# A change to a kernel

A Trainium2 kernel in raw Bass. Each change is traced through the code before it is run; then its result is given, and at the end why.

## The inputs

From the reference program:

~~~python
kernel_name = 'mk_conv_seq_d1_conv_nhwc768_r4_406329'
_drawn_inputs = setup_inputs
def setup_inputs(seed: int=0):
    np.random.seed(seed)
    _w = jnp.asarray
    def _rec_inputs():
        import jax
        import jax.numpy as jnp
        _gk = jax.random.key(seed)
        x = -0.0002221 + 1 * jax.random.normal(jax.random.fold_in(_gk, 1), (8, 16, 16, 192), jnp.float32)
        return x
    x = _rec_inputs()
    def _L0_conv_setup():
        import jax, jax.numpy as jnp
        import numpy as np
        B, H, W, C = (8, 16, 16, 192)
        HEADS = 12
        KD = C // HEADS
        WS = 14
        MLP_DIM = 768
        EPS = 1e-06
        def layer_norm(x, g, b):
            mu = jnp.mean(x, axis=-1, keepdims=True)
            var = jnp.var(x, axis=-1, keepdims=True)
            return (x - mu) * jax.lax.rsqrt(var + EPS) * g + b
        key = jax.random.key(seed)
        ks = jax.random.split(key, 10)
        s = 0.02
        return {'x': jax.random.normal(ks[0], (B, H, W, C), jnp.float32), 'ln1_g': jnp.ones((C,), jnp.float32), 'ln1_b': jnp.zeros((C,), jnp.float32), 'qkv_w': jax.random.normal(ks[1], (C, 3 * C), jnp.float32) * s, 'qkv_b': jnp.zeros((3 * C,), jnp.float32), 'proj_w': jax.random.normal(ks[2], (C, C), jnp.float32) * s, 'proj_b': jnp.zeros((C,), jnp.float32), 'rel_h': jax.random.normal(ks[3], (2 * WS - 1, KD), jnp.float32) * s, 'rel_w': jax.random.normal(ks[4], (2 * WS - 1, KD), jnp.float32) * s, 'ln2_g': jnp.ones((C,), jnp.float32), 'ln2_b': jnp.zeros((C,), jnp.float32), 'mlp_w1': jax.random.normal(ks[5], (C, MLP_DIM), jnp.float32) * s, 'mlp_b1': jnp.zeros((MLP_DIM,), jnp.float32), 'mlp_w2': jax.random.normal(ks[6], (MLP_DIM, C), jnp.float32) * s, 'mlp_b2': jnp.zeros((C,), jnp.float32)}
    _L0_conv_all = _L0_conv_setup()
    _L0_conv_in = {k: v for k, v in _L0_conv_all.items() if k in ('ln1_g', 'ln1_b', 'qkv_w', 'qkv_b', 'proj_w', 'proj_b', 'rel_h', 'rel_w', 'ln2_g', 'ln2_b', 'mlp_w1', 'mlp_b1', 'mlp_w2', 'mlp_b2')}
    del _L0_conv_all
    return {'x': x, 'L0_conv_ln1_g': _L0_conv_in['ln1_g'], 'L0_conv_ln1_b': _L0_conv_in['ln1_b'], 'L0_conv_qkv_w': _L0_conv_in['qkv_w'], 'L0_conv_qkv_b': _L0_conv_in['qkv_b'], 'L0_conv_proj_w': _L0_conv_in['proj_w'], 'L0_conv_proj_b': _L0_conv_in['proj_b'], 'L0_conv_rel_h': _L0_conv_in['rel_h'], 'L0_conv_rel_w': _L0_conv_in['rel_w'], 'L0_conv_ln2_g': _L0_conv_in['ln2_g'], 'L0_conv_ln2_b': _L0_conv_in['ln2_b'], 'L0_conv_mlp_w1': _L0_conv_in['mlp_w1'], 'L0_conv_mlp_b1': _L0_conv_in['mlp_b1'], 'L0_conv_mlp_w2': _L0_conv_in['mlp_w2'], 'L0_conv_mlp_b2': _L0_conv_in['mlp_b2']}
def setup_inputs(seed=0):
    import zlib
    import numpy as np
    out = dict(_drawn_inputs(seed))
    spreads = {'L0_conv_ln1_g': (1.0, 0.6),
     'L0_conv_ln1_b': (0.0, 0.8),
     'L0_conv_qkv_b': (0.0, 0.283),
     'L0_conv_proj_b': (0.0, 0.1),
     'L0_conv_ln2_g': (1.0, 0.6),
     'L0_conv_ln2_b': (0.0, 0.8),
     'L0_conv_mlp_b1': (0.0, 0.279),
     'L0_conv_mlp_b2': (0.0, 0.1)}
    factors = {'L0_conv_qkv_w': 6.735, 'L0_conv_rel_h': 8.0, 'L0_conv_rel_w': 8.0}
    for name, (base, spread) in spreads.items():
        noise = np.random.default_rng([zlib.crc32(name.encode()), seed]).standard_normal(out[name].shape)
        drawn = base * np.exp(spread * noise) if base else spread * noise
        out[name] = jnp.asarray(drawn.astype(out[name].dtype))
    for name, factor in factors.items():
        out[name] = (out[name] * factor).astype(out[name].dtype)
    return out
~~~

## The kernel

This version passes the check below. Parts that the changes do not touch are left out, as marked.

~~~python
from contextlib import ExitStack
import concourse.bass as bass
from concourse import mybir
F32 = mybir.dt.float32
F32R = mybir.dt.float32r
ACT = mybir.ActivationFunctionType
ALU = mybir.AluOpType
AX = mybir.AxisListType
B, H, W, C = 8, 16, 16, 192
HEADS = 12
KD = C // HEADS
WS = 14
MLP = 768
EPS = 1e-6
NIMG = H * W
T = B * NIMG
P = 128
NT = T // P
CHUNK = 512
NCH = T // CHUNK
WIN = WS * WS
HALF = WIN // 2
SIDE = WS * (W - WS)
REST = NIMG - WIN
MAIN = B * WIN
PAIR = 2 * REST
NP = B // 2
PADS = T
KCOLS = T + WIN
R_BIAS = 3 * KD
R_MASK = R_BIAS + 4 * WS
ROWS = P
R_MAX = ROWS - 2
MASKED = -1.0e30
A8 = 8
VD = KD + 1
QUAD = 2 * WIN + PAIR
RING = 3
LEAD = 3
def natural(ap, img0, n):
    return ap[:, img0 * NIMG:(img0 + n) * NIMG].rearrange("p (i h w) -> p i h w", i=n, h=H)
def images_of(group):
    first = 4 * (group % 2) + group // 2
    return first, first + 2
def rest(ap):
    return ap[:, MAIN:T].rearrange("p (i t) -> p i t", i=B)
def window_attention_block(nc, x, qkv_w, proj_w, mlp_w1, mlp_w2, vectors, rows, rel, kconst, qconst, selector,
# ... lines 48 to 50 left out
    with ExitStack() as ctx:
        base = -(-nc.sbuf_base // 32) * 32
        def room(at, *tensors):
            placed = []
            for name, shape, *dt in tensors:
                placed.append(nc.alloc_sbuf_tensor_at(name, shape, dt[0] if dt else F32, offset=at))
                n = 4
                for k in shape[1:]:
                    n *= k
                at += -(-n // 32) * 32
            assert at <= nc.sbuf_usable_end, (at, nc.sbuf_usable_end)
            return at, placed
        def sem(name):
            return ctx.enter_context(nc.semaphore(name))
        ps = ctx.enter_context(nc.psum_tensor("ps", [P, 8, 512], F32))
# ... lines 66 to 73 left out
            ("kop0", [ROWS, KCOLS], F32R), ("kop1", [ROWS, KCOLS], F32R))
        split, (hl0, hl1, hl2, bias8, bias4) = room(
            end, ("hl0", [P, 2, T]), ("hl1", [P, 2, KCOLS]), ("hl2", [P, 2, KCOLS]), ("bias8", [P, 2, 2, T]),
            ("bias4", [P, 2, T]))
        hl = (hl0, hl1, hl2)
        hi, lo = [a[:, 0] for a in hl], [a[:, 1] for a in hl]
        bias = (bias8[:, 0], bias8[:, 1], bias4)
        late, (xres, xn2, h2h, h2l, h2s, b1, gl, w10, w10h, w10l, w11, w11s, w11l, w2t, wp0, wp1, on0, rb,
               sel_in, sel) = room(
            end, ("xres", [P, NT, C]), ("xn2", [P, NT, C]), ("h2h", [P, 2, CHUNK], F32R), ("h2l", [P, 2, CHUNK], F32R),
            ("h2s", [P, 2, CHUNK], F32R), ("b1", [P, 6]), ("gl", [P, 2, 6, CHUNK]), ("w10", [P, MLP]),
            ("w10h", [P, MLP], F32R), ("w10l", [P, MLP], F32R),
            ("w11", [P, MLP]), ("w11s", [P, MLP], F32R), ("w11l", [C - P, MLP], F32R), ("w2t", [P, 6, C]),
            ("wp0", [P, C]), ("wp1", [C - P, C]), ("on0", [P, T]), ("rb", [P, 2, C]),
            ("sel_in", [2 * A8, 2, P]), ("sel", [2 * A8, 2, P], F32R))
        assert late <= split
        gl_at = end + 2 * 4 * NT * C + 3 * 8 * CHUNK + 32
        _, (ht0, ht1, xf0, xf2, xf1, wq0, wq1, relc, reld8, wpe0, wpe1, vb, reld4) = room(
            split, ("ht0", [P, T]), ("ht1", [C - P, T]), ("xf0", [P, T]), ("xf2", [P, T]),
            ("xf1", [P, T]), ("wq0", [P, 3 * C]), ("wq1", [C - P, 3 * C]), ("relc", [P, 2, 2 * WS - 1]),
            ("reld8", [P, 2, 2 * WS - 1, A8]), ("wpe0", [P, C]), ("wpe1", [C - P, C]), ("vb", [P, 2, P]),
            ("reld4", [P, 2, 2 * WS - 1, HEADS - A8]))
        den_parts = kst.rearrange("p (g l c) -> p g l c", g=4, l=2)
        xt = bias8[:, 0].rearrange("p l t -> p (l t)")[:, 0:NT * C].rearrange("p (t c) -> p t c", t=NT)
        htw = (bias4[:, 0], bias4[:, 1])
        _, (qop2, kop2, ppad, osb, prest, ot0, pm) = room(
            split, ("qop2", [ROWS, T], F32R), ("kop2", [ROWS, KCOLS], F32R), ("ppad", [P, 2, B * REST]),
            ("osb", [P, 2, QUAD]), ("prest", [PAIR, B * REST]), ("ot0", [P, T]), ("pm", [P, 4, 2, 2 * WIN]))
        _, (on1,) = room(split, ("on1", [C - P, T]))
        rd = nc.alloc_sbuf_tensor_at("rd", [2 * A8, 2, T], F32R, offset=gl_at)
        ot1 = nc.alloc_sbuf_tensor_at("ot1", [C - P, T], F32, offset=gl_at + 2 * 4 * T)
        qop, kop = (qop0, qop1, qop2), (kop0, kop1, kop2)
        xf = (xf0, xf1, xf2)
        s = {n: sem(n) for n in (
            "w_in", "rel_in", "x0_in", "x1_in", "x2_in", "x3_in", "kst_in", "bs_ready", "var_ready",
            "std_ready", "rstd_ready", "xn_ready", "tp_done", "ht0_ready", "ht1_ready", "proj_done", "xf_ready",
            "hi_ready", "lo_ready", "bias_done", "bhi_ready", "blo_ready", "v_done", "v_ready", "op_in",
            "op_in1", "op_in2", "s_done", "max_ready", "mt_done", "shift_ready", "shift_in", "shift_in1",
            "st_done", "exp_done", "pv_done", "osb_ready", "o_in", "o_in1", "late_in", "rden_ready", "bc_done",
            "on_ready", "pr_done", "pr8_done", "x2_ready", "st2_var", "st2_std", "st2_rstd", "xn2_ready",
            "tp2_done", "h2h_ready", "h2l_ready", "w1_split", "m1_done", "gl_ready", "m2_done", "y_ready",
            "y_out", "chain_dve", "xpb_ready", "parts_ready", "rest_shift_in", "rest_shift_in1", "last_out_in",
            "vec_in", "wpe_in", "vshift_ready", "vshift_done", "rest_hi_ready", "vb_ready", "rb_ready",
            "sel_ready", "b1_done", "b1_ready", "w1_high", "last_den_in", "hidden_in", "res_ready",
            "rd0_in", "rd1_in", "xb2_ready", "pads_ready", "c0_in", "c1_in", "c2_in", "reld_ready", "htw_ready",
            "xn_early", "v_zero", "p_zero", "low_in", "low_in1", "low_in2",
        )}
        op_in = [s["op_in"], s["op_in1"], s["op_in2"]]
        rest_shift_in = [s["rest_shift_in"], s["rest_shift_in1"]]
        low_in = [s["low_in"], s["low_in1"], s["low_in2"]]
        shift_in = [s["shift_in"], s["shift_in1"]]
        o_in = [s["o_in"], s["o_in1"]]
        const_in = [s["c0_in"], s["c1_in"], s["c2_in"]]
        x_in = [s["x0_in"], s["x1_in"], s["x2_in"], s["x3_in"]]
        G1A, B1A, G1B, B1B, G2A, B2A, G2B, B2B = range(8)
        BQKV = 8
        BM1 = 11
        SCL = 17
        BV = 20
        def place(h):
            if h < A8:
                return (0, KD * h), (1, KD * h)
            return (2, KD * (h - A8)), (2, 64 + KD * (h - A8))
# ... lines 137 to 141 left out
            def places(part):
                main = bias[min(kind, 2)][r0:r1, part]
                r = rest(main)
                main = main[:, 0:MAIN].rearrange("p (i h w) -> p i h w", i=B, h=WS)
                side = r[:, :, 0:SIDE].rearrange("p i (h w) -> p i h w", h=WS)
                low = r[:, :, SIDE:REST].rearrange("p i (h w) -> p i h w", w=W)
                if kind % 2 == 0:
                    main, side, low = (a.rearrange("p i h w -> p h i w") for a in (main, side, low))
                    return main[:, 4 * b:4 * b + n], side[:, 4 * b:4 * b + n], low
                main, side, low = (a.rearrange("p i h w -> p w i h") for a in (main, side, low))
                return main[:, 4 * b:4 * b + n], low[:, 4 * b:4 * b + 4], side
# ... lines 153 to 157 left out
        def score_bank(n):
            return (n + (n > 1) + (n > 9)) % 2
        REST_MAX_BANK, MAIN_MAX_BANK = 0, 1
        VALUE_BANKS = (2, 3, 6, 7)
        def spread_bank(j):
            return (1 + j) % 2
        def rest_views(tile_, src):
            o, n = rest(tile_), natural(src, 0, B)
            return ((o[:, :, 0:SIDE].rearrange("p i (h w) -> p i h w", h=WS), n[:, :, 0:WS, WS:W]),
                    (o[:, :, SIDE:REST].rearrange("p i (h w) -> p i h w", w=W), n[:, :, WS:H, :]))
        def output_rows(h):
            dst, r0 = (ot0, KD * h) if h < A8 else (ot1, KD * (h - A8))
            return [(den[32 * (h % 4):32 * (h % 4) + 32, h // 4], osb[KD:P:32, h % 2])] + [
                (dst[r0:r0 + KD, QUAD * j:QUAD * (j + 1)], osb[32 * j:32 * j + KD, h % 2]) for j in range(4)]
        def low_biases_loaded(h):
            return 32 * len(range(h, A8 - 1, -RING))
        def operands_loaded(h):
            return 16 * sum(5 if n < A8 else 6 for n in range(h % RING, h + 1, RING))
        N_LATE, N_HIDDEN = 6 * 16, 5 * 16
        block = ctx.enter_context(nc.Block())
        @block.sync
        def _(sp):
            def load_x(c):
                sp.dma_start(xt[:, 4 * c:4 * c + 4], x_tiles[:, 4 * c:4 * c + 4, :]).then_inc(x_in[c], 16)
            load_x(0)
            sp.dma_start(ident[:], ident_in).then_inc(s["vec_in"], 16)
            sp.dma_start(vec[:], vectors).then_inc(s["vec_in"], 16)
            load_x(1)
            for wt, r0, r1 in ((wq0, 0, P), (wq1, P, C)):
# ... lines 187 to 194 left out
            def lay_constants(slot):
                k, q = kop[slot].bitcast(F32), qop[slot].bitcast(F32)
                for dst, n, c0, w in ((0, B, 0, WIN), (MAIN, NP, WIN, PAIR), (PADS, 1, WIN + PAIR, WIN)):
                    sp.dma_start(k[R_BIAS:ROWS, dst:dst + n * w].rearrange("p (i t) -> p i t", i=n),
                                 kst[R_BIAS:ROWS, c0:c0 + w].unsqueeze(1).to_broadcast([ROWS - R_BIAS, n, w])
                                 ).then_inc(const_in[slot], 16)
                for dst, c0, w in ((0, 0, 2 * WIN), (MAIN, 2 * WIN, PAIR)):
                    sp.dma_start(q[R_MASK:ROWS, dst:dst + NP * w].rearrange("p (i t) -> p i t", i=NP),
                                 kst[0:ROWS - R_MASK, c0:c0 + w].unsqueeze(1).to_broadcast([ROWS - R_MASK, NP, w])
                                 ).then_inc(const_in[slot], 16)
# ... lines 205 to 235 left out
            lay_constants(1)
            sp.dma_start(wpe0[:], proj_w[0:P]).then_inc(s["wpe_in"], 16)
            sp.dma_start(wpe1[:], proj_w[P:C]).then_inc(s["wpe_in"], 16)
            load_operands(0)
            load_operands(1)
            sp.wait_ge(s["bias_done"], 8)
            sp.wait_ge(s["htw_ready"], 2 * NCH + 4)
            lay_constants(2)
            load_operands(2)
            sp.wait_ge(s["vshift_ready"], 1)
            for h in range(HEADS):
                if h and h + 2 < HEADS:
                    load_operands(h + 2)
                if h == HEADS - 3:
                    for n in range(HEADS - RING, HEADS):
                        sp.wait_ge(op_in[n % RING], operands_loaded(n))
                        sp.wait_ge(low_in[n % RING], low_biases_loaded(n))
                    for dst, src in ((sel_in[:], selector), (rb[:, 0], rows[0:1, :].to_broadcast([P, C])),
                                     (rb[:, 1], rows[1:2, :].to_broadcast([P, C])), (wp0[:], proj_w[0:P]),
                                     (xres[:, 0:NT // 2], x_tiles[:, 0:NT // 2]), (xres[:, NT // 2:NT], x_tiles[:, NT // 2:NT])):
                        sp.dma_start(dst, src).then_inc(s["late_in"], 16)
                if h == HEADS - 2:
                    sp.wait_ge(s["rden_ready"], 2)
                    for k in range(2):
                        for l in range(2):
                            sp.dma_start(rd[A8 * l + 4 * k:A8 * l + 4 * (k + 1), 0].bitcast(F32),
                                         den_parts[:, k, l]).then_inc(s["rd0_in"], 16)
                    for dst, src in ((wp1[:], proj_w[P:C]), (w10[:], mlp_w1[0:P]), (w11[0:C - P], mlp_w1[P:C]),
                                     (w11[C - P:P], mlp_w1[P:C]), (w2t[:], mlp_w2.rearrange("(m p) c -> p m c", p=P))):
                        sp.dma_start(dst, src).then_inc(s["hidden_in"], 16)
            sp.wait_ge(s["osb_ready"], 2 * HEADS)
            for n, (dst, src) in enumerate(output_rows(HEADS - 1)):
                sp.dma_start(dst, src).then_inc(s["last_out_in"] if n else s["last_den_in"], 16)
            sp.wait_ge(s["rden_ready"], 3)
            for l in range(2):
                sp.dma_start(rd[4 * l:4 * (l + 1), 1].bitcast(F32), den_parts[:, 2, l]).then_inc(s["rd1_in"], 16)
            for t in range(0, NT, 2):
                sp.wait_ge(s["y_ready"], t // 2 + 1)
                sp.dma_start(out_tiles[:, t:t + 2], xn2[:, t:t + 2]).then_inc(s["y_out"], 16)
            sp.wait_ge(s["y_out"], 16 * (NT // 2))
        @block.gpsimd
        def _(pool):
            g = nc.gpsimd
            def normalise(c):
                pool.wait_ge(x_in[c], 16)
                pool.wait_ge(s["rstd_ready"], c + 1)
                for k in range(4):
                    t = 4 * c + k
                    g.tensor_scalar(xt[:, 4 * c + k], xt[:, 4 * c + k], rstd[:, t:t + 1], nmr[:, t:t + 1],
                                    ALU.mult, ALU.add).then_inc(s["xn_ready"], 1)
            def split_lo(m, c):
                pool.wait_ge(s["hi_ready"], 3 * c + m + 1)
                n = slice(2 * c * WIN, 2 * (c + 1) * WIN)
                g.tensor_tensor(lo[m][:, n].rearrange("p (i h w) -> p i h w", i=2, h=WS).bitcast(F32R),
                                natural(xf[m], 2 * c, 2)[:, :, 0:WS, 0:WS],
                                hi[m][:, n].rearrange("p (i h w) -> p i h w", i=2, h=WS),
                                ALU.subtract).then_inc(s["lo_ready"], 1)
            def relative_tables():
                pool.wait_ge(s["rel_in"], 16 * A8)
                for d, nh in ((reld8, A8), (reld4, HEADS - A8)):
                    g.tensor_tensor(d[:].rearrange("p a r j -> p (a r) j"),
                                    relc[:].rearrange("p a r -> p (a r)").unsqueeze(2).to_broadcast([P, 2 * (2 * WS - 1), nh]),
                                    vec[:, 24:24 + nh].unsqueeze(1).to_broadcast([P, 2 * (2 * WS - 1), nh]),
                                    ALU.mult).then_inc(s["reld_ready"], 1)
            for n, a_ in enumerate((v_main, v_pad)):
                g.memset(a_[3 * P // 4:], 0.0).then_inc(s["v_zero"], 1)
                pool.wait_ge(s["v_zero"], n + 1)
            normalise(2)
            normalise(3)
            relative_tables()
            for c in range(NCH):
                for m in range(3):
                    split_lo(m, c)
            pool.wait_ge(s["bs_ready"], 1)
            def pads(m, n):
                b_ = bs[:, m:m + 1].to_broadcast([P, WIN])
                g.tensor_copy(hi[m][:, PADS:KCOLS].bitcast(F32R), b_).then_inc(s["pads_ready"], 1)
                pool.wait_ge(s["pads_ready"], 2 * n + 1)
                g.tensor_tensor(lo[m][:, PADS:KCOLS].bitcast(F32R), b_, hi[m][:, PADS:KCOLS],
                                ALU.subtract).then_inc(s["pads_ready"], 1)
            pads(1, 0)
            pads(2, 1)
            pool.wait_ge(s["bias_done"], 8)
            pool.wait_ge(s["lo_ready"], 18)
            pool.wait_ge(s["pads_ready"], 4)
            g.memset(ppad[3 * P // 4:], 0.0).then_inc(s["p_zero"], 1)
            pool.wait_ge(s["v_done"], 10)
            pool.wait_ge(s["vshift_done"], 1)
            pool.wait_ge(s["p_zero"], 1)
            g.memset(pm[3 * P // 4:], 0.0).then_inc(s["p_zero"], 1)
            pool.wait_ge(s["p_zero"], 2)
            def store_heads_output(h):
                pool.wait_ge(s["osb_ready"], 2 * (h + 1))
                for dst, src in output_rows(h):
                    pool.dma_start(dst, src).then_inc(o_in[h % 2], 16)
            def load_low_biases(h):
                n = HEADS - A8
                pool.wait_ge(s["st_done"], 6 * (h - RING + 1))
                pool.wait_ge(s["blo_ready"], 16)
                for a_ in range(2):
                    r0 = 64 * a_ + h - A8
                    pool.dma_start(qop[h % RING].bitcast(F32)[R_BIAS + 2 * a_ + 1:R_MASK:4],
                                   bias4[r0:r0 + n * (WS - 1) + 1:n, 1]).then_inc(low_in[h % RING], 16)
            for h in range(HEADS - 2):
                if A8 <= h + RING < HEADS:
                    load_low_biases(h + RING)
                store_heads_output(h)
            pool.wait_ge(s["late_in"], N_LATE)
            g.tensor_tensor(rb[:, 0], rb[:, 0], vshift[:], ALU.add).then_inc(s["rb_ready"], 1)
            pool.wait_ge(s["rb_ready"], 1)
            for c in range(NCH):
                g.tensor_tensor(xres[:, 4 * c:4 * c + 4], xres[:, 4 * c:4 * c + 4],
                                rb[:, 0:1].to_broadcast([P, 4, C]), ALU.add).then_inc(s["xpb_ready"], 1)
            store_heads_output(HEADS - 2)
            for t in range(NT):
                if t % 4 == 0:
                    pool.wait_ge(s["st2_rstd"], t // 4 + 1)
                g.tensor_scalar(xn2[:, t], xres[:, t], rstd[:, t:t + 1], nmr[:, t:t + 1],
                                ALU.mult, ALU.add).then_inc(s["xn2_ready"], 1)
                if t % 4 == 3:
                    c = t // 4
                    pool.wait_ge(s["xn2_ready"], t + 1)
                    g.tensor_tensor(xres[:, 4 * c:4 * c + 4], xres[:, 4 * c:4 * c + 4],
                                    rb[:, 1:2].to_broadcast([P, 4, C]), ALU.add).then_inc(s["xb2_ready"], 1)
        @block.scalar
        def _(act):
            a = nc.scalar
            def std_of(c):
                act.wait_ge(s["var_ready"], c + 1)
                a.activation(std[:, 4 * c:4 * c + 4], var[:, 4 * c:4 * c + 4], ACT.Sqrt).then_inc(s["std_ready"], 1)
            def channels0(c):
                act.wait_ge(s["tp_done"], 2 * c + 1)
                a.activation(ht0[:, c * CHUNK:(c + 1) * CHUNK], ps[:, c % 2, :], ACT.Identity,
                             scale=vec[:, G1A:G1A + 1], bias=vec[:, B1A:B1A + 1]).then_inc(s["ht0_ready"], 1)
            def unit(m, c):
                u = 3 * c + m
                act.wait_ge(s["proj_done"], u + 1)
                a.activation(xf[m][:, c * CHUNK:(c + 1) * CHUNK], ps[:, 4 + u % 4, :], ACT.Identity,
                             scale=vec[:, SCL + m:SCL + m + 1], bias=bs[:, m:m + 1]).then_inc(s["xf_ready"], 1)
            act.wait_ge(s["vec_in"], 2 * 16)
            std_of(0)
# ... lines 377 to 390 left out
            def bias_hi(v):
                act.wait_ge(s["bias_done"], v + 1)
                for src, high, _ in bias_views(v):
                    o = a.copy(high.bitcast(F32R), src)
                o.then_inc(s["bhi_ready"], 1)
            for v in range(8):
                bias_hi(v)
            for u in range(10):
                act.wait_ge(s["v_done"], u + 1)
                if u == 0:
                    act.wait_ge(s["v_zero"], 2)
                n = HALF if u < 8 else PAIR
                src = ps[0:n, VALUE_BANKS[u % 4], 0:2 * C].rearrange("p (k h d) -> p k h d", k=2, h=HEADS)
# ... lines 404 to 411 left out
            def main_shifts(h):
                act.wait_ge(s["mt_done"], 2 * h + 1)
                if h >= 2:
                    act.wait_ge(shift_in[h % 2], 16 * (h // 2))
                a.copy(shift[:, h % 2].bitcast(F32R), ps[0:4 * B, MAIN_MAX_BANK, 0:HALF]).then_inc(s["shift_ready"], 1)
                act.wait_ge(s["shift_ready"], 2 * h + 1)
                act.dma_start(qop[h % RING].bitcast(F32)[R_MAX:ROWS, 0:MAIN], shift[:, h % 2]).then_inc(shift_in[h % 2], 16)
            def rest_shifts(h):
                act.wait_ge(s["mt_done"], 2 * h + 2)
                if h >= 2:
                    act.wait_ge(rest_shift_in[h % 2], 16 * (h // 2))
                a.copy(shift_rest[:, h % 2].bitcast(F32R), ps[0:2 * NP, REST_MAX_BANK, 0:PAIR]).then_inc(s["shift_ready"], 1)
                act.wait_ge(s["shift_ready"], 2 * h + 2)
                act.dma_start(qop[h % RING].bitcast(F32)[R_MAX:ROWS, MAIN:T], shift_rest[:, h % 2]).then_inc(rest_shift_in[h % 2], 16)
            def exp_group(h, gi):
                n = 6 * h + gi
                if n == 0:
                    act.wait_ge(s["p_zero"], 2)
                act.wait_ge(s["st_done"], n + 1)
                if h == 0 and gi == 0:
                    act.wait_ge(s["blo_ready"], 16)
                b0 = 2 + 2 * (n % 2)
                if gi < 4:
                    if h:
                        act.wait_ge(s["pv_done"], 4 * (h - 1) + gi // 2 + 1)
                    a.activation(pm[0:HALF, gi], ps[0:HALF, b0:b0 + 2, 0:2 * WIN], ACT.Exp).then_inc(s["exp_done"], 1)
                elif gi == 4:
                    if h:
                        act.wait_ge(s["pv_done"], 4 * h)
                    a.activation(ppad[0:HALF], ps[0:HALF, b0:b0 + 2, 0:B * REST], ACT.Exp).then_inc(s["exp_done"], 1)
                else:
                    a.activation(prest[:], ps[0:PAIR, b0, 0:B * REST], ACT.Exp).then_inc(s["exp_done"], 1)
            def main_output(h):
                if h >= 2:
                    act.wait_ge(o_in[h % 2], 5 * 16 * (h // 2))
                act.wait_ge(s["pv_done"], 4 * h + 2)
                a.copy(osb[:, h % 2, 0:2 * WIN], ps[:, 6, 0:2 * WIN]).then_inc(s["osb_ready"], 1)
            def rest_output(h):
                act.wait_ge(s["pv_done"], 4 * h + 4)
                a.copy(osb[:, h % 2, 2 * WIN:QUAD], ps[:, 7, 0:PAIR]).then_inc(s["osb_ready"], 1)
            main_shifts(0)
            for v in range(12, 16):
                bias_hi(v)
            rest_shifts(0)
            def hidden_weights_high():
                act.wait_ge(s["hidden_in"], N_HIDDEN)
                a.activation(w10h[:], w10[:], ACT.Identity, scale=vec[:, G2A:G2A + 1]).then_inc(s["w1_high"], 1)
                a.activation(w11s[:], w11[:], ACT.Identity, scale=vec[:, G2B:G2B + 1]).then_inc(s["w1_high"], 1)
            for h in range(HEADS):
# ... lines 461 to 472 left out
            def second_std(k):
                n = slice(4 * k, 4 * (k + 1))
                act.wait_ge(s["st2_var"], k + 1)
                a.activation(std[:, n], var[:, n], ACT.Sqrt).then_inc(s["st2_std"], 1)
            def second_channels(c):
                if c >= 2:
                    act.wait_ge(s["m1_done"], 6 * (c - 1))
                act.wait_ge(s["tp2_done"], 2 * c + 1)
                a.copy(h2h[:, c % 2], ps[:, 6 + c % 2, :]).then_inc(s["h2h_ready"], 1)
                act.wait_ge(s["tp2_done"], 2 * c + 2)
                a.copy(h2s[0:C - P, c % 2], ps[0:C - P, c % 2, :]).then_inc(s["h2h_ready"], 1)
# ... lines 484 to 499 left out
        def _(dve):
            v_ = nc.vector
            n_chain = [0]
            def after(ins):
                n_chain[0] += 1
                ins.then_inc(s["chain_dve"], 1)
                dve.wait_ge(s["chain_dve"], n_chain[0])
            def stats_of(src, tiles):
                for t in tiles:
                    o = v_.bn_stats(stats[:, t], src(t))
                after(o)
                for t in tiles:
                    o = v_.bn_aggr(mv[:, t], stats[:, t])
                after(o)
            def rstd_of(t0, t1):
                after(v_.reciprocal(rstd[:, t0:t1], std[:, t0:t1]))
                return v_.scalar_tensor_tensor(nmr[:, t0:t1], mv[:, t0:t1, 0], -1.0, rstd[:, t0:t1], ALU.mult, ALU.mult)
# ... lines 517 to 524 left out
            def early_stats(c):
                dve.wait_ge(x_in[c], 16)
                stats_of(lambda t: xt[:, t], range(4 * c, 4 * c + 4))
                v_.tensor_scalar(var[:, 4 * c:4 * c + 4], mv[:, 4 * c:4 * c + 4, 1], EPS, None,
                                 ALU.add).then_inc(s["var_ready"], 1)
            def early_rstd(c):
                dve.wait_ge(s["std_ready"], c + 1)
                rstd_of(4 * c, 4 * c + 4).then_inc(s["rstd_ready"], 1)
            def channels1(c):
                dve.wait_ge(s["tp_done"], 2 * c + 2)
                v_.tensor_scalar(ht1[:, c * CHUNK:(c + 1) * CHUNK], ps[0:64, 2 + c % 2, :], vec[0:64, G1B:G1B + 1],
                                 vec[0:64, B1B:B1B + 1], ALU.mult, ALU.add).then_inc(s["ht1_ready"], 1)
            def split_hi(m, c):
                dve.wait_ge(s["xf_ready"], 3 * c + m + 1)
                v_.tensor_copy(hi[m][:, 2 * c * WIN:2 * (c + 1) * WIN].rearrange("p (i h w) -> p i h w", i=2, h=WS).bitcast(F32R),
                               natural(xf[m], 2 * c, 2)[:, :, 0:WS, 0:WS]).then_inc(s["hi_ready"], 1)
            def window_order(c):
                dve.wait_ge(s["ht0_ready"], c + 1)
                dve.wait_ge(s["ht1_ready"], c + 1)
                for kc, (ht, r) in enumerate(((ht0, P), (ht1, C - P))):
                    v_.tensor_copy(htw[kc][0:r, 2 * c * WIN:2 * (c + 1) * WIN].rearrange("p (i h w) -> p i h w", i=2, h=WS),
                                   natural(ht, 2 * c, 2)[:, :, 0:WS, 0:WS]).then_inc(s["htw_ready"], 1)
                if c == NCH - 1:
                    for kc, (ht, r) in enumerate(((ht0, P), (ht1, C - P))):
                        for o, i in rest_views(htw[kc][0:r], ht):
                            v_.tensor_copy(o, i).then_inc(s["htw_ready"], 1)
            def normalise_early(c):
                dve.wait_ge(s["rstd_ready"], c + 1)
                for t in range(4 * c, 4 * c + 4):
                    v_.tensor_scalar(xt[:, t], xt[:, t], rstd[:, t:t + 1], nmr[:, t:t + 1],
                                     ALU.mult, ALU.add).then_inc(s["xn_early"], 1)
            early_stats(0)
            early_stats(1)
# ... lines 558 to 578 left out
            v_.tensor_copy(vb[:, 0], vec[:, BV:BV + 1].to_broadcast([P, P]))
            v_.tensor_copy(vb[:, 1], vec[:, BV + 1:BV + 2].to_broadcast([P, P])).then_inc(s["vb_ready"], 1)
            def bias_lo(v):
                dve.wait_ge(s["bhi_ready"], v + 1)
                if v == 8:
                    dve.wait_ge(s["v_done"], 10)
                for src, high, low in bias_views(v):
                    o = v_.tensor_tensor(low.bitcast(F32R), src, high, ALU.subtract)
                o.then_inc(s["blo_ready"], 1)
            for v in range(8):
                bias_lo(v)
            def maxima(h, n):
# ... lines 591 to 594 left out
                if n < B:
                    v_.tensor_reduce(nmax[0:HALF, h % 2, 2 * n:2 * n + 2],
                                     ps[0:HALF, bank, 0:2 * WIN].rearrange("p (t k) -> p t k", t=2),
                                     AX.X, ALU.max, negate=True).then_inc(s["max_ready"], 1)
                else:
                    p_ = 2 * B + n - B
                    v_.tensor_reduce(nmax[:, h % 2, p_:p_ + 1], ps[0:PAIR, bank, 0:PAIR + WIN],
                                     AX.X, ALU.max, negate=True).then_inc(s["max_ready"], 1)
            def maxima_parts(high, low, m, n_done):
                dve.wait_ge(s["max_ready"], n_done)
                after(v_.tensor_copy(high.bitcast(F32R), m))
                v_.tensor_tensor(low.bitcast(F32R), m, high, ALU.subtract).then_inc(s["parts_ready"], 1)
            def reciprocal_parts(k):
                after(v_.reciprocal(den[:, k], den[:, k]))
                high, low = den_parts[:, k, 0], den_parts[:, k, 1]
                after(v_.tensor_copy(high.bitcast(F32R), den[:, k]))
                v_.tensor_tensor(low.bitcast(F32R), den[:, k], high, ALU.subtract).then_inc(s["rden_ready"], 1)
# ... lines 612 to 631 left out
            def tokens_of(ap, j):
                n = natural(ap, 2 * j, 2)
                return n[:, :, 0:WS, 0:WS], n[:, :, 0:WS, WS:W], n[:, :, WS:H, :]
            def in_quadrant(ap):
                r = ap[:, 2 * WIN:QUAD].rearrange("p (i t) -> p i t", i=2)
                return (ap[:, 0:2 * WIN].rearrange("p (i h w) -> p i h w", i=2, h=WS),
                        r[:, :, 0:SIDE].rearrange("p i (h w) -> p i h w", h=WS),
                        r[:, :, SIDE:REST].rearrange("p i (h w) -> p i h w", w=W))
            def normalise(k, j):
                dst, src, n = ((on0, ot0, P), (on1, ot1, C - P))[k]
                dve.wait_ge(s["bc_done"], 4 * k + j + 1)
                for d, x1, x2 in zip(tokens_of(dst[0:n], j), in_quadrant(src[0:n, QUAD * j:QUAD * (j + 1)]),
                                     in_quadrant(ps[0:n, spread_bank(j), :])):
                    o = v_.tensor_tensor(d, x1, x2, ALU.mult)
                o.then_inc(s["on_ready"], 1)
            def residual_of_eight(u):
                dve.wait_ge(s["pr8_done"], u + 1)
                dve.wait_ge(s["xpb_ready"], u // 2 + 1)
                v_.tensor_tensor(xres[:, 2 * u:2 * u + 2], ps[:, u % 2, 0:2 * C].rearrange("p (k c) -> p k c", k=2),
                                 xres[:, 2 * u:2 * u + 2], ALU.add).then_inc(s["res_ready"], 1)
            dve.wait_ge(s["late_in"], N_LATE)
            v_.tensor_copy(sel[:], sel_in[:]).then_inc(s["sel_ready"], 1)
            for j in range(4):
                normalise(0, j)
            dve.wait_ge(s["w1_high"], 2)
            v_.scalar_tensor_tensor(w10l[:], w10[:], vec[:, G2A:G2A + 1], w10h[:], ALU.mult,
                                    ALU.subtract).then_inc(s["w1_split"], 1)
            v_.scalar_tensor_tensor(w11l[:], w11[0:C - P], vec[0:C - P, G2B:G2B + 1], w11s[0:C - P], ALU.mult,
                                    ALU.subtract).then_inc(s["w1_split"], 1)
            for u in range(NT // 2):
                residual_of_eight(u)
                if u == 5:
                    dve.wait_ge(o_in[0], 5 * 16 * HEADS // 2)
                    dve.wait_ge(o_in[1], 5 * 16 * (HEADS // 2 - 1))
                    dve.wait_ge(s["last_den_in"], 16)
                    reciprocal_parts(2)
            dve.wait_ge(s["b1_done"], 1)
            v_.tensor_tensor(b1[:], ps[:, 2, 0:6], vec[:, BM1:BM1 + 6], ALU.add).then_inc(s["b1_ready"], 1)
            dve.wait_ge(s["last_out_in"], 4 * 16)
            def residual(c):
# ... lines 672 to 686 left out
            def second_rstd(c):
                dve.wait_ge(s["st2_std"], c + 1)
                rstd_of(4 * c, 4 * (c + 1)).then_inc(s["st2_rstd"], 1)
# ... lines 690 to 697 left out
            def second_channels_lo(c):
                dve.wait_ge(s["h2h_ready"], 2 * c + 2)
                if c >= 2:
                    dve.wait_ge(s["m1_done"], 6 * (c - 1))
                v_.tensor_tensor(h2l[:, c % 2], ps[:, 6 + c % 2, :], h2h[:, c % 2], ALU.subtract).then_inc(s["h2l_ready"], 1)
                v_.tensor_tensor(h2s[C - P:P, c % 2], ps[0:C - P, c % 2, :], h2s[0:C - P, c % 2],
                                 ALU.subtract).then_inc(s["h2l_ready"], 1)
            def results(c):
                for u in (2 * c, 2 * c + 1):
                    dve.wait_ge(s["m2_done"], u + 1)
                    dve.wait_ge(s["xb2_ready"], c + 1)
                    v_.tensor_tensor(xn2[:, 2 * u:2 * u + 2], ps[:, 4 + u % 2, 0:2 * C].rearrange("p (k c) -> p k c", k=2),
                                     xres[:, 2 * u:2 * u + 2], ALU.add).then_inc(s["y_ready"], 1)
# ... lines 711 to 722 left out
        def _(pe):
            mm = nc.tensor.matmul
            pe.wait_ge(s["vec_in"], 2 * 16)
            def transposes(c, src, done, banks, evac, n):
                if c >= 2:
                    for e in evac:
                        pe.wait_ge(e, n * (c - 1))
                for k in range(4):
                    o = nc.tensor.transpose(ps[:, banks[0] + c % 2, P * k:P * (k + 1)], src(c, k)[:, 0:P], ident[:])
                o.then_inc(done, 1)
                for k in range(4):
                    o = nc.tensor.transpose(ps[0:64, banks[1] + c % 2, P * k:P * (k + 1)], src(c, k)[:, P:C], ident[:])
                o.then_inc(done, 1)
            def project(c):
                cols = slice(c * CHUNK, (c + 1) * CHUNK)
                pe.wait_ge(s["w_in"], 8 * 16)
                pe.wait_ge(s["ht0_ready"], c + 1)
                pe.wait_ge(s["ht1_ready"], c + 1)
                for m in range(3):
                    u = 3 * c + m
                    if u >= 4:
                        pe.wait_ge(s["xf_ready"], u - 3)
                    for k, (wt, ht) in enumerate(((wq0, ht0), (wq1, ht1))):
                        o = mm(ps[:, 4 + u % 4, :], wt[:, P * m:P * (m + 1)], ht[:, cols], start=(k == 0), stop=(k == 1))
                    o.then_inc(s["proj_done"], 1)
            def early_src(c, k):
                return xt[:, 4 * c + k]
            for c in range(NCH):
                if c < 2:
                    pe.wait_ge(s["xn_early"], 4 * (c + 1))
                else:
                    pe.wait_ge(s["xn_ready"], 4 * (c - 1))
# ... lines 755 to 796 left out
            def values_bias():
                pe.wait_ge(s["wpe_in"], 32)
                pe.wait_ge(s["vb_ready"], 1)
                pe.wait_ge(s["v_ready"], 9)
                mm(ps[:, 2, 0:C], vb[:, 0], wpe0[:], start=True, stop=False)
                mm(ps[:, 2, 0:C], vb[0:C - P, 1], wpe1[:], start=False, stop=True).then_inc(s["vshift_done"], 1)
            for u in range(4):
                values(u)
            def score_piece(h, n):
                k, bank = 12 * h + n, score_bank(n)
                q, kk = qop[h % RING], kop[h % RING]
                if n == 0:
                    pe.wait_ge(op_in[h % RING], operands_loaded(h))
                    if h >= A8:
                        pe.wait_ge(low_in[h % RING], low_biases_loaded(h))
                    pe.wait_ge(const_in[h % RING], 5 * 16)
                if n in (2, 10):
# ... lines 814 to 831 left out
            def main_max_rows(h):
                pe.wait_ge(s["max_ready"], 12 * h + 9)
                pe.wait_ge(s["parts_ready"], 2 * h + 1)
                nc.tensor.transpose(ps[0:4 * B, MAIN_MAX_BANK, 0:HALF], parts[:, h % 2, :],
                                    ident[0:HALF, 0:HALF]).then_inc(s["mt_done"], 1)
            def rest_max_rows(h):
                pe.wait_ge(s["parts_ready"], 2 * h + 2)
                if h + 1 < HEADS:
                    pe.wait_ge(s["max_ready"], 12 * (h + 1) + 1)
                nc.tensor.transpose(ps[0:2 * NP, REST_MAX_BANK, 0:PAIR], parts_rest[:, h % 2, :],
                                    ident[0:PAIR, 0:PAIR]).then_inc(s["mt_done"], 1)
            def weights(h, gi):
                n = 6 * h + gi
# ... lines 845 to 870 left out
            def sums(h, gi):
# ... lines 872 to 888 left out
                else:
                    for p_ in range(NP):
                        o = mm(ps[32 * p_:32 * p_ + VD, 7, 0:PAIR], v_rest[:, p_, h, :],
                               prest[:, PAIR * p_:PAIR * (p_ + 1)], start=False, stop=True)
                o.then_inc(s["pv_done"], 1)
            def spread(k, j):
                n, heads = ((P, A8), (C - P, HEADS - A8))[k]
# ... lines 896 to 901 left out
                    pe.wait_ge(s["on_ready"], j - 1)
                elif k and j < 2:
                    pe.wait_ge(s["res_ready"], NT // 2)
                elif k:
                    pe.wait_ge(s["on_ready"], 4 + j - 1)
                mm(ps[0:n, spread_bank(j), :], sel[0:2 * heads, k, 0:n], rd[0:2 * heads, k, QUAD * j:QUAD * (j + 1)],
                   start=True, stop=True).then_inc(s["bc_done"], 1)
            def shift_of_hidden():
                pe.wait_ge(s["hidden_in"], N_HIDDEN)
                pe.wait_ge(s["exp_done"], 6 * HEADS)
                for m in range(6):
                    mm(ps[:, 2, m:m + 1], w10[:, P * m:P * (m + 1)], vec[:, B2A:B2A + 1], start=True, stop=False)
                    o = mm(ps[:, 2, m:m + 1], w11[0:C - P, P * m:P * (m + 1)], vec[0:C - P, B2B:B2B + 1], start=False, stop=True)
                o.then_inc(s["b1_done"], 1)
            def projection_of_eight(u):
                pe.wait_ge(s["on_ready"], 4)
                if u >= 2:
                    pe.wait_ge(s["res_ready"], u - 1)
                for k in range(2):
                    t = 2 * u + k
                    o = mm(ps[:, u % 2, C * k:C * (k + 1)], on0[:, P * t:P * (t + 1)], wp0[:], start=True, stop=True)
                o.then_inc(s["pr8_done"], 1)
            def scores_for_maxima(g):
                h, n = g // 12 + 1, g % 12
                if n == 10 and h < HEADS:
                    main_max_rows(h)
                if n == 2 and h <= HEADS:
                    rest_max_rows(h - 1)
                if h < HEADS:
                    score_piece(h, n)
# ... lines 932 to 958 left out
                        elif gi == 4:
                            projection_of_eight(0)
                        else:
                            projection_of_eight(1)
            sums(HEADS - 1, 5)
            for u in range(2, NT // 2):
                projection_of_eight(u)
            shift_of_hidden()
            def projection(c):
                for u in (2 * c, 2 * c + 1):
                    if u == 0:
                        pe.wait_ge(s["b1_ready"], 1)
                    if u >= 4:
                        pe.wait_ge(s["x2_ready"], u - 3)
                    pe.wait_ge(s["on_ready"], 4 + c + 1)
                    for k in range(2):
                        t = 2 * u + k
                        o = mm(ps[:, 2 + u % 4, C * k:C * (k + 1)], on1[:, P * t:P * (t + 1)], wp1[:], start=True, stop=True)
                    o.then_inc(s["pr_done"], 1)
            spread(1, 0)
            spread(1, 1)
            projection(0)
            spread(1, 2)
            projection(1)
            spread(1, 3)
            projection(2)
            def late_src(c, k):
                return xn2[:, 4 * c + k]
            def second_transposes(c):
                if c == 0:
                    pe.wait_ge(s["osb_ready"], 2 * HEADS)
                    pe.wait_ge(s["on_ready"], 8)
                pe.wait_ge(s["xn2_ready"], 4 * (c + 1))
                transposes(c, late_src, s["tp2_done"], (6, 0), (s["h2h_ready"], s["h2l_ready"]), 2)
            def hidden(c):
                pe.wait_ge(s["h2h_ready"], 2 * (c + 1))
                pe.wait_ge(s["h2l_ready"], 2 * (c + 1))
                for m in range(6):
                    n = 6 * c + m
                    if n == 0:
                        pe.wait_ge(s["w1_split"], 2)
                        pe.wait_ge(s["x2_ready"], 6)
                    if n >= 2:
                        pe.wait_ge(s["gl_ready"], n - 1)
                    terms = ((w10h, h2h[:, c % 2]), (w10l, h2h[:, c % 2]), (w10h, h2l[:, c % 2]),
                             (w11s, h2s[:, c % 2]), (w11l, h2s[0:C - P, c % 2]))
                    for i, (wt, ht) in enumerate(terms):
                        o = mm(ps[:, 2 + n % 2, :], wt[:, P * m:P * (m + 1)], ht, start=(i == 0), stop=(i == 4))
                    o.then_inc(s["m1_done"], 1)
                    if m == 1 and c + 1 < NCH:
                        second_transposes(c + 1)
            def second_layer(c):
                pe.wait_ge(s["gl_ready"], 6 * (c + 1))
                for u in (2 * c, 2 * c + 1):
                    if u == 0:
                        pe.wait_ge(s["x2_ready"], NT // 2)
                    if u >= 2:
                        pe.wait_ge(s["y_ready"], u - 1)
# ... lines 1017 to 1053 left out
    for n, (_, _, cls) in enumerate(cols[WIN:WIN + PAIR]):
        q[R_MASK + cls, 2 * WIN + n] = 1.0
    return k[R_BIAS:], q[R_MASK:]
def kernel(**inputs):
# ... lines 1058 to 1093 left out
    args = {n: nc.dram_tensor(f"in_{n}", a.shape, _mybir.dt.from_np(a.dtype), kind="ExternalInput").ap()
            for n, a in arrays.items()}
    args["out"] = nc.dram_tensor("out_0", (B, H, W, C), _mybir.dt.float32, kind="ExternalOutput").ap()
# ... lines 1097 to 1100 left out
~~~

## The check

Each version is built for the chip and then run in the instruction-level simulator with its race detector on. The run must end, and the outputs must be finite and agree with the reference within bounds. A version can fail by a data race, a semaphore race, a deadlock, NaN or inf, wrong values, a read of memory that it has not written, or a refusal by the build. The simulator fills memory that was never written with NaN and refuses most reads of bytes that still belong to an earlier tile. The race detector takes semaphore waits and drains, with what follows from them, as order. Queue order serves between TensorE's matmuls and transposes, except in the row-tile case below; on another engine it does not order a compute instruction's write after an earlier compute instruction's read, whatever the distance. It also counts as data races, when nothing orders them, two engines on one PSUM bank and 32-partition quadrant, reads included; two matmuls from different row tiles of one tiling mode into one bank and quadrant; and two Pool instructions in which different Q7 cores both read or both write the same 16 partitions, the cores being counted from each operand's start partition. A wait on an engine's compute instruction covers its earlier compute instructions. Most reads of SBUF or PSUM bytes last written under another tensor's name are refused, padding included.

## Change 1, to the kernel above

~~~diff
--- before.py
+++ after.py
@@ -83,8 +83,8 @@
             end, ("xres", [P, NT, C]), ("xn2", [P, NT, C]), ("h2h", [P, 2, CHUNK], F32R), ("h2l", [P, 2, CHUNK], F32R),
             ("h2s", [P, 2, CHUNK], F32R), ("b1", [P, 6]), ("gl", [P, 2, 6, CHUNK]), ("w10", [P, MLP]),
             ("w10h", [P, MLP], F32R), ("w10l", [P, MLP], F32R),
-            ("w11", [P, MLP]), ("w11s", [P, MLP], F32R), ("w11l", [C - P, MLP], F32R), ("w2t", [P, 6, C]),
-            ("wp0", [P, C]), ("wp1", [C - P, C]), ("on0", [P, T]), ("rb", [P, 2, C]),
+            ("w11", [P, MLP]), ("w11s", [P, MLP], F32R), ("w11l", [P, MLP], F32R), ("w2t", [P, 6, C]),
+            ("wp0", [P, C]), ("wp1", [P, C]), ("on0", [P, T]), ("rb", [P, 2, C]),
             ("sel_in", [2 * A8, 2, P]), ("sel", [2 * A8, 2, P], F32R))
         assert late <= split
         gl_at = end + 2 * 4 * NT * C + 3 * 8 * CHUNK + 32
@@ -96,10 +96,11 @@
         den_parts = kst.rearrange("p (g l c) -> p g l c", g=4, l=2)
         xt = bias8[:, 0].rearrange("p l t -> p (l t)")[:, 0:NT * C].rearrange("p (t c) -> p t c", t=NT)
         htw = (bias4[:, 0], bias4[:, 1])
-        _, (qop2, kop2, ppad, osb, prest, ot0, pm) = room(
+        pm_at, (qop2, kop2, ppad, osb, prest, ot0) = room(
             split, ("qop2", [ROWS, T], F32R), ("kop2", [ROWS, KCOLS], F32R), ("ppad", [P, 2, B * REST]),
-            ("osb", [P, 2, QUAD]), ("prest", [PAIR, B * REST]), ("ot0", [P, T]), ("pm", [P, 4, 2, 2 * WIN]))
-        _, (on1,) = room(split, ("on1", [C - P, T]))
+            ("osb", [P, 2, QUAD]), ("prest", [PAIR, B * REST]), ("ot0", [P, T]))
+        _, (pm,) = room(pm_at, ("pm", [P, 4, 2, 2 * WIN]))
+        _, (on1,) = room(pm_at, ("on1", [P, T]))
         rd = nc.alloc_sbuf_tensor_at("rd", [2 * A8, 2, T], F32R, offset=gl_at)
         ot1 = nc.alloc_sbuf_tensor_at("ot1", [C - P, T], F32, offset=gl_at + 2 * 4 * T)
         qop, kop = (qop0, qop1, qop2), (kop0, kop1, kop2)
@@ -116,7 +117,7 @@
             "vec_in", "wpe_in", "vshift_ready", "vshift_done", "rest_hi_ready", "vb_ready", "rb_ready",
             "sel_ready", "b1_done", "b1_ready", "w1_high", "last_den_in", "hidden_in", "res_ready",
             "rd0_in", "rd1_in", "xb2_ready", "pads_ready", "c0_in", "c1_in", "c2_in", "reld_ready", "htw_ready",
-            "xn_early", "v_zero", "p_zero", "low_in", "low_in1", "low_in2",
+            "xn_early", "v_zero", "p_zero", "wp_zero", "low_in", "low_in1", "low_in2",
         )}
         op_in = [s["op_in"], s["op_in1"], s["op_in2"]]
         rest_shift_in = [s["rest_shift_in"], s["rest_shift_in1"]]
@@ -260,7 +261,7 @@
                         for l in range(2):
                             sp.dma_start(rd[A8 * l + 4 * k:A8 * l + 4 * (k + 1), 0].bitcast(F32),
                                          den_parts[:, k, l]).then_inc(s["rd0_in"], 16)
-                    for dst, src in ((wp1[:], proj_w[P:C]), (w10[:], mlp_w1[0:P]), (w11[0:C - P], mlp_w1[P:C]),
+                    for dst, src in ((wp1[0:C - P], proj_w[P:C]), (w10[:], mlp_w1[0:P]), (w11[0:C - P], mlp_w1[P:C]),
                                      (w11[C - P:P], mlp_w1[P:C]), (w2t[:], mlp_w2.rearrange("(m p) c -> p m c", p=P))):
                         sp.dma_start(dst, src).then_inc(s["hidden_in"], 16)
             sp.wait_ge(s["osb_ready"], 2 * HEADS)
@@ -341,6 +342,8 @@
                     load_low_biases(h + RING)
                 store_heads_output(h)
             pool.wait_ge(s["late_in"], N_LATE)
+            g.memset(wp1[C - P:P], 0.0).then_inc(s["wp_zero"], 1)
+            pool.wait_ge(s["wp_zero"], 1)
             g.tensor_tensor(rb[:, 0], rb[:, 0], vshift[:], ALU.add).then_inc(s["rb_ready"], 1)
             pool.wait_ge(s["rb_ready"], 1)
             for c in range(NCH):
@@ -656,7 +659,7 @@
             dve.wait_ge(s["w1_high"], 2)
             v_.scalar_tensor_tensor(w10l[:], w10[:], vec[:, G2A:G2A + 1], w10h[:], ALU.mult,
                                     ALU.subtract).then_inc(s["w1_split"], 1)
-            v_.scalar_tensor_tensor(w11l[:], w11[0:C - P], vec[0:C - P, G2B:G2B + 1], w11s[0:C - P], ALU.mult,
+            v_.scalar_tensor_tensor(w11l[:], w11[:], vec[:, G2B:G2B + 1], w11s[:], ALU.mult,
                                     ALU.subtract).then_inc(s["w1_split"], 1)
             for u in range(NT // 2):
                 residual_of_eight(u)
@@ -911,7 +914,7 @@
                 pe.wait_ge(s["exp_done"], 6 * HEADS)
                 for m in range(6):
                     mm(ps[:, 2, m:m + 1], w10[:, P * m:P * (m + 1)], vec[:, B2A:B2A + 1], start=True, stop=False)
-                    o = mm(ps[:, 2, m:m + 1], w11[0:C - P, P * m:P * (m + 1)], vec[0:C - P, B2B:B2B + 1], start=False, stop=True)
+                    o = mm(ps[:, 2, m:m + 1], w11[:, P * m:P * (m + 1)], vec[:, B2B:B2B + 1], start=False, stop=True)
                 o.then_inc(s["b1_done"], 1)
             def projection_of_eight(u):
                 pe.wait_ge(s["on_ready"], 4)
@@ -968,6 +971,7 @@
                 for u in (2 * c, 2 * c + 1):
                     if u == 0:
                         pe.wait_ge(s["b1_ready"], 1)
+                        pe.wait_ge(s["wp_zero"], 1)
                     if u >= 4:
                         pe.wait_ge(s["x2_ready"], u - 3)
                     pe.wait_ge(s["on_ready"], 4 + c + 1)
@@ -1001,7 +1005,7 @@
                     if n >= 2:
                         pe.wait_ge(s["gl_ready"], n - 1)
                     terms = ((w10h, h2h[:, c % 2]), (w10l, h2h[:, c % 2]), (w10h, h2l[:, c % 2]),
-                             (w11s, h2s[:, c % 2]), (w11l, h2s[0:C - P, c % 2]))
+                             (w11s, h2s[:, c % 2]), (w11l, h2s[:, c % 2]))
                     for i, (wt, ht) in enumerate(terms):
                         o = mm(ps[:, 2 + n % 2, :], wt[:, P * m:P * (m + 1)], ht, start=(i == 0), stop=(i == 4))
                     o.then_inc(s["m1_done"], 1)
~~~

### Trace

1. The diff, hunk by hunk.
- Hunk 1: `w11l` and `wp1` grow from 64 to 128 partitions; free sizes are unchanged.
- Hunk 2: `pm` is placed at `pm_at`, the end of `ot0`. `on1` moves from `split` to `pm_at` and grows to `[P, T]`.
- Hunk 3: new semaphore `wp_zero`.
- Hunk 4: the load of `proj_w[P:C]` targets `wp1[0:C - P]`.
- Hunk 5: Pool memset of `wp1[64:128]`, with an increment of and wait on `wp_zero`.
- Hunk 6: the `w11l` split covers 128 partitions of `w11`, `vec[:, G2B]`, `w11s`.
- Hunk 7: the second matmul of `shift_of_hidden` contracts over 128 rows of `w11` and `vec[:, B2B]`.
- Hunk 8: `projection` waits on `wp_zero` at `u == 0`.
- Hunk 9: the fifth term of `hidden` uses all 128 rows of `h2s`.

2. Do addresses move (hunks 1, 2)? `room` sizes a tensor from `shape[1:]` only, so `w11l` keeps 3072 bytes, `wp1` 768 and `on1` 8192 per partition. `late` and `gl_at` are unchanged. `pm` begins where the single `room` call placed it, after `ot0`, and spans 4·2·392·4 = 12544 bytes. `on1` fits inside it, so no space is added.

3. What does `on1` alias now? Before, it lay over `qop2`. Now it covers bytes 0..8191 of `pm` on all 128 partitions. The writers of `pm` are:
- `g.memset(pm[3 * P // 4:], 0.0)`, partitions 96..127;
- `a.activation(pm[0:HALF, gi], ...)`, partitions 0..97, gi = 0..3, 3136 bytes each.

Every byte under `on1` is therefore written under the name `pm` first, for twelve heads.

4. Is the write of `on1` ordered after the last reads of `pm`? The reads of `pm` are in `sums`, whose lines are partly left out. `sums(HEADS - 1, 5)` is issued on TensorE before `spread(1, 0)`. `normalise(1, j)` waits `bc_done >= 4 + j + 1`, which is 5 for j = 0 and 8 for j = 3, incremented by the `spread(1, j)` matmul. The Trainium skill, "TensorE: Matmul & The Clock Gate", states that matmuls start and end in program order, so that wait covers the earlier `sums` matmuls. The last Exp into `pm` is covered by `pe.wait_ge(s["exp_done"], 6 * HEADS)` in `shift_of_hidden`, which precedes `spread(1, 0)`. The overwrite is ordered.

5. Who writes `on1`, and on which partitions? The only printed writer is `normalise`, which the diff leaves alone: `dst, src, n = ((on0, ot0, P), (on1, ot1, C - P))[k]` and `tokens_of(dst[0:n], j)`. For k = 1, n = 64. Trips j = 0, 1, 2, 3 cover columns 0..511, 512..1023, 1024..1535 and 1536..2047 of partitions 0..63. The diff adds a memset for `wp1` and none for `on1`. Partitions 64..127 are never written under the name `on1`.

6. Who reads `on1`? `projection` has `mm(ps[:, 2 + u % 4, C * k:C * (k + 1)], on1[:, P * t:P * (t + 1)], wp1[:], start=True, stop=True)`. The slice `on1[:, ...]` now spans 128 partitions and `wp1[:]` does too, so the shapes agree: K = 128, M = 128, N = 192. First trip: c = 0, u = 0, t = 0, bank 2, columns 0..127, bytes 0..511, after `on_ready >= 5`. On partitions 64..97 those bytes are the last Exp output in `pm[:, 0, 0, 0:128]`, and on 98..127 they are the memset's zeros, both written as `pm`. A middle trip (t = 7, bytes 3584..4095, gi = 1) and the last (t = 15, bytes 7680..8191, gi = 2) do the same. The stale values are finite and meet zero rows of `wp1`, so the product is unchanged arithmetically. The check refuses most reads of bytes last written under another tensor's name, padding included, and this matmul's read is one of them, on every schedule.

7. The new memset (hunks 3, 4, 5, 8). Is it legal and ordered?
- GpSimd writes SBUF from partition 64 for 64 partitions, an fp32 tensor.
- The earlier tenants of those bytes are `hl0`..`bias4`. `late_in` reaching `N_LATE` = 96 follows the SP waits on `op_in` and `low_in` for heads 9..11, so the operand loads out of those tensors have completed.
- The SP load writes partitions 0..63 only, disjoint from the memset.
- The next Pool instruction, the `rb` add over 128 partitions, stands behind `pool.wait_ge(s["wp_zero"], 1)`. Before the memset come DMA issues, and the previous Pool compute ended at `p_zero >= 2`.
- `wp_zero` has one increment and two waits at 1.
- TensorE sees the load through `hidden_in` in `shift_of_hidden` and the zeros through the new wait. Pool reaches the memset without needing anything from `projection`, so no cycle forms.

This part closes.

8. The `w11l` split (hunk 6). `w11` is loaded twice, to rows 0..63 and 64..127, both counted in `N_HIDDEN` = 80. `w11s[:]` is written over 128 rows with `scale=vec[:, G2B:G2B + 1]`, and the DVE waits `w1_high >= 2`. All inputs start at partition 0. Rows 64..127 of `w11l` become the low part of whatever `w11s` holds there; every read is of bytes written under its own name.

9. The fifth term (hunk 9). `h2s[0:64]` is the high part (`second_channels`) and `h2s[64:128]` the low part (`second_channels_lo`); `hidden` waits for both with `2 * (c + 1)`. The fourth term already reads all 128 rows. The new rows add low × low, a small term that belongs to the exact product if rows 64..127 of `G2B` repeat the gain. Shapes agree at K = 128.

10. The bias matmul (hunk 7). Rows 64..127 of `w11` repeat `mlp_w1[P:C]`. The result stays right only if rows 64..127 of column `B2B` are zero; if they repeat the bias, the 64-channel contribution to `b1` doubles. `vec[:]` is loaded whole, so the read itself is of written bytes. The lines of `kernel` that build `vectors` are left out, so this stays open. Either way it would show only at the output comparison.

11. Weighing. The fault of steps 5 and 6 is certain on every schedule: the first matmul of `projection(0)` reads partitions 64..127 of `on1`, last written as `pm`. The possible doubling in step 10 is issued earlier but is finite and would be judged only after a run that ends. The simulator should stop first at the refused read. No race or deadlock was found ahead of it, and the operands are legal for the build. The forecast is a read of memory that still holds another tensor's data.

Verdict before the run: it reads memory that it has not written, or goes out of bounds (chance of passing: 4 in 100).

### Result

The version read memory that it had not written, or went out of bounds.

~~~text
RuntimeError: Attempt to read data for sbuf tensor on1_118 (id: 75) accessed memory that's potentially conflicting with
  - pm_117 (line 56, 
~~~

## Trying a fix

Steps 5 and 6 found it: `on1_118` is read on partitions 64..127 where `pm_117` wrote last; the message is cut after "line 56,". The repair must zero `on1[C - P:P]` after the last `sums`, before `projection(0)`. Pool can do that while keeping K = 128.

~~~diff
--- before.py
+++ after.py
@@ -351,4 +351,8 @@
                                 rb[:, 0:1].to_broadcast([P, 4, C]), ALU.add).then_inc(s["xpb_ready"], 1)
             store_heads_output(HEADS - 2)
+            pool.wait_ge(s["xpb_ready"], NCH)
+            pool.wait_ge(s["pv_done"], 4 * HEADS)
+            g.memset(on1[C - P:P], 0.0).then_inc(s["wp_zero"], 1)
+            pool.wait_ge(s["wp_zero"], 2)
             for t in range(NT):
                 if t % 4 == 0:
@@ -972,5 +976,5 @@
                     if u == 0:
                         pe.wait_ge(s["b1_ready"], 1)
-                        pe.wait_ge(s["wp_zero"], 1)
+                        pe.wait_ge(s["wp_zero"], 2)
                     if u >= 4:
                         pe.wait_ge(s["x2_ready"], u - 3)
~~~

`pv_done` at 48 orders the memset after the last use of `pm`; `wp_zero` at 2 orders it before the first read. The waits on `xpb_ready` and `wp_zero` part Pool instructions whose cores differ on partitions 64..127. Pool needs nothing from `projection` before the memset, so no deadlock is expected. The chief risk is step 10: rows 64..127 of column `B2B` may repeat the bias and give wrong values. Chance of passing: 70 in 100.

The patched version passed the check.

The run confirms the repair within the simulator's check (the patched version was not run on a chip); no run tested the `xpb_ready` wait alone. The memset cures the refused read but has more order than needed. It need not come "after the last `sums`": `exp_group` reuses `pm` at `4 * (h - 1) + gi // 2 + 1`, so 46 suffices by those waits, and 48 also waits for two later sums; the lines of `sums` that read `pm` are left out. Slicing both `projection` operands to 64 rows would also mend it, undoing part of the change.

## Why change 1 failed

The check's rule decides: most reads of bytes last written under another tensor's name are refused, this matmul's among them, whatever their values. In the original kernel `on1` had 64 partitions, all written by `normalise`, so `projection` read only rows written under that name.

By the code only the checker objects: the stale words are exponentials or zeros and meet the zeroed `wp1[C - P:P]`, adding nothing while finite (not run on a chip). The memset of `on1` therefore only quiets the check: by the code the sums are the same with or without it.

The trace in hindsight. Steps 5 and 6 decided it. The memset covers partitions 96..127 and the Exp overwrites 96 and 97, so step 6 is right that 98..127 hold zeros. Step 4 rested on the left-out `sums`, step 10 on the left-out `kernel`. Step 7 names too many earlier tenants of the bytes of `wp1`: by the sizes in `room` they start 85280 bytes after `end` and `bias4` starts at 85056, so of `hl0`..`bias4` only `bias4` lay there; its conclusion is unchanged. The patched version keeps the 128-row `w11l`, fifth term and `vec[:, B2B:B2B + 1]` matmul unchanged, so the doubts of steps 9 and 10 are answered as far as the check reaches: with those lines in place the outputs agree with the reference within bounds. The lines that build `vectors` are not printed.

To carry over. When an operand is widened over more partitions, even where its partner is zero, check that the added partitions of every operand are written under their own names before the first read, and after the last access to the tensor they alias.
